# Two transformer layers over 1024 tokens with fp4-rounded gated feed-forward

A Trainium2 kernel in raw Bass, and a series of changes to it. Each change is traced through the code, then its result is given.

The kernel runs `PASSES` = 4 passes of 256 tokens, each pass as two tiles `j` of 128 tokens. SP loads the inputs and weights and stores the results, PE does the matmuls and the transposes into PSUM, ACT and DVE empty PSUM and do most of the elementwise work, and Pool raises variances to the power -0.5 and does part of the fp4 rounding. PSUM banks are handed out by rings that pair a `free_sem` and a `full_sem` per bank, and other dependencies have counted semaphores, such as `ld`, `filled`, `var_ready` and `rstd_ready`. Operands that need precision are kept as a high part that ACT copies and a low part that DVE subtracts; the biases `tok_b`, `ff_b` and `b1_qkv` hold the high part in rows 0 to 31 and the low part in rows 32 to 63 of `bias_parts` and enter PSUM by a matmul with `pick_r`. Layer-norm statistics have one slot per norm `k`, per tile `j` and per `s`, where `s` is 1 only in the last pass.

## The inputs

The reference program's inputs, by name, type and shape:

~~~text
x: float32 [64, 256, 32]
L0_tok_W: float32 [256, 512]
L0_tok_b: float32 [256]
L0_tok_gamma: float32 [256]
L0_tok_beta: float32 [256]
L0_attn_w_qkv: float32 [256, 3072]
L0_attn_w_gates: float32 [256, 16]
L0_attn_w_out: float32 [1024, 256]
L0_ffn_weight: float32 [256, 256]
L0_ffn_aux_weight1: float32 [256, 256]
L0_ffn_aux_weight2: float32 [256, 256]
L0_ffn_bias: float32 [256]
L1_attn_W_qkv: float32 [256, 768]
L1_attn_b_qkv: float32 [768]
L1_attn_W_proj: float32 [256, 256]
L1_attn_b_proj: float32 [256]
L1_ffn_w_gate: float32 [704, 256]
L1_ffn_w_up: float32 [704, 256]
L1_ffn_w_down: float32 [256, 704]
~~~

## The kernel

This version passes the check below. Parts that the changes do not touch are left out, as marked.

~~~python
import numpy as np
import concourse.bass as bass
from concourse import mybir
from contextlib import ExitStack
FP32 = mybir.dt.float32
FP32R = mybir.dt.float32r
BF16 = mybir.dt.bfloat16
U32 = mybir.dt.uint32
ALU = mybir.AluOpType
ACT = mybir.ActivationFunctionType
AX = mybir.AxisListType
P = 128
TOKENS, D = 1024, 256
PAIR = 2 * P
PASSES = TOKENS // PAIR
LAST = PASSES - 1
PATCH = 512
SEQ = 16
KC = D // P
H0, DH0 = 16, 64
INNER = H0 * DH0
SOFTCAP = 50.0
H1, DH1 = 16, 16
REACH = (0, 1, 2, 4, 8)
FF = 704
HALF = FF // 2
FC = -(-FF // P)
BLOCK = 16
EPS = 1e-5
MASKED = -3e38
CAPPED = -100.0
BELOW_ONE = float(np.float32(1 - 2.0 ** -24))
SLOTS = 3
QKVG = 3 * INNER + H0
V_COLS = [(2 * INNER, 6), (2 * INNER + 384, 6), (2 * INNER + 768, 4)]
PARTS = {"qkv0": (0, 512), "qkv1": (512, 1024), "qkv2": (1024, 1536), "qkv3": (1536, 2048),
         "qkv4": (2048, 2816), "qkv5": (2816, QKVG)}
ORDER = {e: order.split() for e, order in {
# ... lines 39 to 110 left out
CONST_COLS = P + 32 + 32 + 2 + P
# ... lines 112 to 121 left out
    def claim(self, pe, i, use):
        b, k = self.at[use, i]
        if k:
            pe.wait_ge(self.free_sem[b], k)
        return self.bank(i, use)
    def filled(self, i, use):
        return self.full_sem[self.at[use, i][0]]
# ... lines 129 to 134 left out
    def read_out(self, eng, i, *uses):
        last = {}
        for use in uses:
            b, k = self.at[use, i]
            last[b] = max(k, last.get(b, 0))
        for b, k in last.items():
            eng.wait_ge(self.free_sem[b], k + 1)
# ... lines 142 to 150 left out
class Steps:
    def __init__(self, eng, sem):
        self.eng, self.sem, self.n = eng, sem, 0
    def done(self, ins):
        ins.then_inc(self.sem, 1)
        self.n += 1
        return ins
    def wait(self):
        self.eng.wait_ge(self.sem, self.n)
def program(nc, x, tok_w, tok_b, tok_gamma, tok_beta, w_qkv, w_gates, w_out, ff_w, ff_a1, ff_a2,
            ff_b, w1_qkv, b1_qkv, w1_proj, b1_proj, w_gate, w_up, w_down, consts, out):
    ctx = ExitStack()
    with ctx:
        def sb(name, shape, dt=FP32):
            return ctx.enter_context(nc.sbuf_tensor(name, shape, dt))
        def sem(name):
            return ctx.enter_context(nc.semaphore(name))
        def floats(buffers):
            return sum(int(np.prod(s[1:])) for _, s, _ in buffers)
        def sharing(*lists):
            made = []
            for buffers in lists:
                with ExitStack() as scope:
                    made += [scope.enter_context(nc.sbuf_tensor(name, shape, dt)) for name, shape, dt in buffers]
            longest = max(lists, key=floats)
            sb("of_" + longest[0][0], [P, floats(longest)])
            return made
        cst = sb("cst", [P, CONST_COLS])
        o = 0
        ident = cst[:, o:o + P]; o += P
        causal = cst[:, o:o + 32]; o += 32
        fenwick = cst[:, o:o + 32]; o += 32
        parity = cst[:, o:o + 2]; o += 2
        pick = cst[0:64, o:o + P]
        rows = sb("rows", [P, 3, D])
        gamma_r, beta_r, bp_r = (rows[:, n, :] for n in range(3))
        bias_parts = sb("bias_parts", [P, 5 * D], FP32R)
        tokb_p, ffb_p, b1_p = bias_parts[0:64, 0:D], bias_parts[0:64, D:2 * D], bias_parts[0:64, 2 * D:5 * D]
        pick_r = sb("pick_r", [P, P], FP32R)
        ident_16 = sb("ident_16", [P, P], BF16)
        fenwick_16 = sb("fenwick_16", [P, 32], BF16)
        minus_half = sb("minus_half", [P, 1])
        tokw_h = sb("tokw_hi", [P, PATCH // P, D], FP32R)
        tokw_l = sb("tokw_lo", [P, PATCH // P, D], FP32R)
        def lists(s):
            small = [(f"{k}{s}", shape, dt) for k, shape, dt in (
                ("n_", [P, 2, D], FP32), ("nT_", [P, 2, KC, P], FP32))]
# ... lines 198 to 219 left out
        with ExitStack() as under:
            wqkv_raw = under.enter_context(nc.sbuf_tensor("wqkv_raw", [P, KC, QKVG], FP32))
# ... lines 222 to 252 left out
        tokw_raw, c1T, probs = sharing([("tokw_raw", [P, KC, PATCH], FP32)], [("c1T", [P, KC, D], FP32)],
                                       [("probs", [P, 2, 2, H0 // 2, 32], FP32)])
        gate_t = sb("gate_t", [P, 2, H0])
        rden = sb("rden", [P, H0])
        fac = sb("fac", [P, H0])
        o_sb = sb("o_sb", [P, INNER])
        oT = sb("oT", [P, INNER // P, P])
        v1_a = sb("v1_a", [P, 2, H1, DH1 + 1])
        qs = sb("qs", [P, 2, 2, 2, FF // BLOCK])
        ln_st = sb("ln_st", [P, 2, 5, 2, 6])
        ln_mv = sb("ln_mv", [P, 2, 5, 2, 2])
        ln_ve = sb("ln_ve", [P, 2, 5, 2])
        ln_rs = sb("ln_rs", [P, 2, 5, 2])
        with ExitStack() as raw_ctx:
            def raw(name, shape):
                return raw_ctx.enter_context(nc.sbuf_tensor(name, shape, FP32))
            wgu_raw = raw("wgu_raw", [P, 2, FC, D])
            wdn_raw = raw("wdn_raw", [P, KC, FF])
            wq_n = [raw(f"wq_n{k}", [P, FF]) for k in range(2)]
            wq_s = [raw(f"wq_s{k}", [P, 2, FF // BLOCK]) for k in range(2)]
            wq_m = raw("wq_m", [P, FF])
# ... lines 274 to 276 left out
        def which(i):
            return int(i == LAST)
        def of(k, i, j=""):
            return (made_b if which(i) else made_a)[f"{k}{'b' if which(i) else 'a'}{j}"]
# ... lines 281 to 287 left out
        psum = ctx.enter_context(nc.psum_tensor("psum", [P, 8, 512], FP32))
# ... lines 289 to 314 left out
                                                       lambda s, i: s in prep_uses or not which(i)))
        late = Ring(psum, (2, 3, 4), full, free, uses(second_uses, lambda s, i: which(i)))
        prep = early
        def ring2(i):
            return late if which(i) else early
        ld = {k: sem("loaded_" + k) for k in
              ("consts", "tokw", "rows", "biases", "tokb", "qkv0", "qkv1", "qkv2", "qkv3", "qkv4", "qkv5",
               "wout", "ffw", "w1", "wproj", "gate", "up", "down")}
        x_loaded = sem("x_loaded")
        filled = {k: sem("filled_" + k) for k in ("minus_half", "raw_rows", "ones", "ones_b", "tables")}
        DIRECT = [f"qkv{p}" for p in range(6)] + ["w1"]
        w_hi = {k: sem("high_" + k) for k in DIRECT}
        w_lo = {k: sem("low_" + k) for k in DIRECT}
        bias_hi = {k: sem("high_" + k) for k in ("tokb", "biases")}
        bias_lo = {k: sem("low_" + k) for k in ("tokb", "biases")}
        prep_hi = {k: sem("high_" + k) for k in ("tok_w", "gate0", "gate1", "up0", "up1")}
        w_scaled = sem("w_scaled")
        w_divided = sem("w_divided")
        w_masked = sem("w_masked")
# ... lines 334 to 338 left out
        LN = [f"{k}_{j}" for k in range(5) for j in range(2)]
# ... lines 340 to 371 left out
        def in_blocks(v):
            return v.rearrange("p (b e) -> p b e", e=BLOCK)
# ... lines 374 to 377 left out
        def _(sp):
            def load_w(k, dst, src, **kw):
                sp.dma_start(dst, src, **kw).then_inc(ld[k], 16)
            def part(k):
                a, b = PARTS[k]
                b = min(b, 3 * INNER)
                load_w(k, wqkv_raw[:, :, a:b], w_qkv[:, a:b].rearrange("(c p) n -> p c n", p=P))
                if k == "qkv5":
                    load_w(k, wqkv_raw[:, :, b:QKVG], w_gates.rearrange("(c p) n -> p c n", p=P))
            def load(i):
                if i:
                    ring1.made(sp, i - 1, "xT0", "xT1")
                sp.dma_start(x_in[:, :, :], x_v[i]).then_inc(x_loaded, 16)
            def store(j):
                def stage(i):
                    ring2(i).read_out(sp, i, f"down_{j}")
                    sp.dma_start(out_v[i][:, j, :], res_(i, j)).then_inc(stored[j], 16)
                return stage
            load_w("consts", cst[:, :], consts)
            load_w("tokw", tokw_raw[:, :, :], tok_w.rearrange("(c p) f -> p c f", p=P))
            load(0)
            load_w("tokb", bias_raw[0:64, 0:D], tok_b.partition_broadcast(64))
            for n_, v in enumerate((tok_gamma, tok_beta, b1_proj)):
                load_w("rows", rows[:, n_, :], v.partition_broadcast(P))
            part("qkv3")
            part("qkv0")
            load_w("biases", bias_raw[0:64, D:2 * D], ff_b.partition_broadcast(64))
            load_w("biases", bias_raw[0:64, 2 * D:5 * D], b1_qkv.partition_broadcast(64))
            part("qkv2")
            part("qkv1")
            part("qkv4")
            part("qkv5")
            whole = FF // P
            for m, (k, v) in enumerate((("gate", w_gate), ("up", w_up))):
                load_w(k, wgu_raw[:, m, 0:whole, :], v[0:whole * P, :].rearrange("(c p) n -> p c n", p=P))
                load_w(k, wgu_raw[0:FF - whole * P, m, whole, :], v[whole * P:FF, :])
                if m == 0:
                    for n_, w in enumerate((ff_w, ff_a1, ff_a2)):
                        load_w("ffw", ffw_raw[:, n_], w.rearrange("(c p) n -> p c n", p=P))
            load_w("down", wdn_raw[:, :, :], w_down.rearrange("(c p) n -> p c n", p=P))
            load_w("w1", w1_raw[:, :, :], w1_qkv.rearrange("(c p) n -> p c n", p=P))
            load_w("wproj", wproj_s[:, :, :], w1_proj.rearrange("(c p) n -> p c n", p=P))
            load(1)
            prep.made(sp, 0, "ffwT", "c1T", "ffc")
            load_w("wout", wout_s[:, :, :], w_out.rearrange("(c p) n -> p c n", p=P))
            run("sp", {"load": load, "store_0": store(0), "store_1": store(1)})
            for j in range(2):
                sp.wait_ge(stored[j], 16 * PASSES)
        @block.gpsimd
        def _(pool):
            nc.gpsimd.memset(minus_half[:, :], -0.5).then_inc(filled["minus_half"], 1)
            pool.wait_ge(filled["minus_half"], 1)
            nc.gpsimd.memset(wgu_raw[FF % P:P, :, FC - 1, :], 0.0).then_inc(filled["raw_rows"], 1)
            pool.wait_ge(filled["raw_rows"], 1)
            nc.gpsimd.memset(v_aug[:, :, :, DH0:DH0 + 1], 1.0).then_inc(filled["ones"], 1)
            nc.gpsimd.memset(v1_a[:, :, :, DH1:DH1 + 1], 1.0).then_inc(filled["ones"], 1)
            def power(k, j):
                def stage(i):
                    s = which(i)
                    pool.wait_ge(var_ready[f"{k}_{j}"], i + 1)
                    nc.gpsimd.tensor_tensor(ln_rs[:, s, k, j:j + 1], ln_ve[:, s, k, j:j + 1], minus_half[:, :],
                                            ALU.pow).then_inc(rstd_ready[f"{k}_{j}"], 1)
                return stage
            def bias_h2(j):
                def stage(i):
                    pool.wait_ge(n_ready[f"3_{j}"], i + 1)
                    if i == 0:
                        pool.wait_ge(ld["rows"], 16 * 3)
                    nc.gpsimd.tensor_tensor(res_(i, j), res_(i, j), bp_r, ALU.add).then_inc(h2_biased[j], 1)
                return stage
            def fp4_divide(n_):
                def stage(i):
                    v, xn, m_, scale, inv = fp4_buffers(n_)
                    pool.wait_ge(w_scaled, n_ + 1)
                    nc.gpsimd.tensor_tensor(in_blocks(xn), in_blocks(v), over_blocks(inv),
                                            ALU.mult).then_inc(w_divided, 1)
                return stage
            def fp4_round(n_):
                def stage(i):
                    v, xn, m_, scale, inv = fp4_buffers(n_)
                    pool.wait_ge(w_magic, n_ + 1)
                    nc.gpsimd.tensor_tensor(xn, xn, m_, ALU.add).then_inc(w_rounding, 1)
                    pool.wait_ge(w_rounding, 2 * n_ + 1)
                    nc.gpsimd.tensor_tensor(xn, xn, m_, ALU.subtract).then_inc(w_rounding, 1)
                    pool.wait_ge(w_rounding, 2 * n_ + 2)
                    nc.gpsimd.tensor_tensor(in_blocks(v), in_blocks(xn), over_blocks(scale),
                                            ALU.mult).then_inc(w_quantised, 1)
                return stage
            def ones_b(i):
                ring1.made(pool, i, *[f"qk{m}" for m in range(8)], *[f"v{j}{g}" for j in range(2) for g in range(3)])
                nc.gpsimd.memset(v1_b[:, :, :, DH1:DH1 + 1], 1.0).then_inc(filled["ones_b"], 1)
            run("pool", {**{f"tok{j}": power(0, j) for j in range(2)}, **{f"tokln{j}": power(1, j) for j in range(2)},
                         **{f"ln{k}_{j}": power(k, j) for k in (2, 3, 4) for j in range(2)},
                         "bias_0": bias_h2(0), "bias_1": bias_h2(1), "ones": ones_b,
                         **{f"divide{n_}": fp4_divide(n_) for n_ in range(8)},
                         **{f"round{n_}": fp4_round(n_) for n_ in range(8)}})
        @block.scalar
        def _(act):
            def copy(dst, src):
                return nc.scalar.activation(dst, src, ACT.Copy)
            def split(k):
                def stage(i):
                    hi, _, raw = split_parts[k]
                    act.wait_ge(ld[k], 32 if k == "qkv5" else 16)
                    copy(hi, raw).then_inc(w_hi[k], 1)
                return stage
            def tables(i):
                act.wait_ge(ld["consts"], 16)
                copy(pick_r[0:64, :], pick)
                act.wait_ge(ld["tokb"], 16)
                copy(tokb_p, bias_raw[0:64, 0:D]).then_inc(bias_hi["tokb"], 1)
            def split_b(i):
                copy(ident_16[:, :], ident)
                copy(fenwick_16[:, :], fenwick).then_inc(filled["tables"], 1)
                act.wait_ge(ld["biases"], 32)
                copy(bias_parts[0:64, D:5 * D], bias_raw[0:64, D:5 * D]).then_inc(bias_hi["biases"], 1)
            def turn_tok(i):
                for c in range(2):
                    b = prep.ready(act, 0, f"tok_w{c}")
                    copy(tokw_h[:, 2 * c:2 * c + 2, :], b.rearrange("p (k n) -> p k n", k=2)).then_inc(
                        prep_hi["tok_w"], 1)
            def out_of_psum(use, dst, after=()):
                def stage(i):
                    prep.made(act, 0, *after)
                    b = prep.ready(act, 0, use)
                    copy(dst, b.rearrange("p (k n) -> p k n", k=KC)).then_inc(prep.emptied(0, use), 1)
                return stage
            def turn_gu(m, w, k):
                def stage(i):
                    for r in range(2):
                        cols = 512 if r == 0 else FF - 512
                        b = prep.ready(act, 0, f"wgu{m}{k}{r}")
                        copy(wgu_h[:, k, m, 512 * r:512 * r + cols], b[:, 0:cols]).then_inc(prep_hi[f"{w}{k}"], 1)
                return stage
            def turn_down(i):
                for g in range(3):
                    b = prep.ready(act, 0, f"wdn{g}").rearrange("p (k n) -> p k n", k=2)
                    if g < 2:
                        copy(wdn[:, 2 * g:2 * g + 2, :], b).then_inc(prep.emptied(0, f"wdn{g}"), 1)
                    else:
                        copy(wdn[:, 4, :], b[:, 0, :])
                        copy(wdn[0:64, 5, :], b[0:64, 1, :]).then_inc(prep.emptied(0, f"wdn{g}"), 1)
            def xT(j):
                def stage(i):
                    ring1.made(act, i if j else i - 1, f"tok{1 - j}")
                    b = ring1.ready(act, i, f"xT{j}")
                    copy(xT_hi[:, :, :], b.rearrange("p (k t) -> p k t", t=P)).then_inc(x_hi, 1)
                return stage
            ON_A = [f"qk{m}" for m in range(8)] + [f"v{j}{g}" for j in range(2) for g in range(3)]
            def aT(i):
                ring1.made(act, i - 1, *ON_A)
                b = ring1.ready(act, i, "aT")
                copy(aT_hi[:, :, :], b.rearrange("p (k t) -> p k t", k=KC)).then_inc(a_hi, 1)
            def qk(m):
                def stage(i):
                    if i == 0:
                        act.wait_ge(bias_lo["tokb"], 1)
                        act.wait_ge(bias_lo["biases"], 1)
                    ring1.made(act, i - 1, "s00", "s01", "s10", "s11")
                    b = ring1.ready(act, i, f"qk{m}")
# ... lines 538 to 540 left out
            def v(j, g):
                def stage(i):
                    heads = V_COLS[g][1]
                    act.wait_ge(filled["ones"], 2)
                    if i:
                        act.wait_ge(mix_done, 2 * (i - 1) + j + 1)
# ... lines 547 to 575 left out
                def stage(i):
                    ring1.made(act, i if j else i - 1, f"out{1 - j}")
                    for g in range(2):
                        b = ring1.ready(act, i, f"oT{j}{g}")
                        copy(oT[:, 4 * g:4 * g + 4, :],
                             b.rearrange("p (k t) -> p k t", t=P)).then_inc(ring1.emptied(i, f"oT{j}{g}"), 1)
                return stage
            def copy_out(use, j, after):
                def stage(i):
                    ring2(i).made(act, kept(i), *after)
                    b = ring2(i).ready(act, i, f"{use}_{j}")
                    copy(of("nT_", i)[:, j], b[:, 0:D].rearrange("p (k t) -> p k t", k=KC)).then_inc(
                        ring2(i).emptied(i, f"{use}_{j}"), 1)
                return stage
            def ffn(j):
                def stage(i):
                    ring2(i).made(act, kept(i), f"down_{j}")
                    b = ring2(i).ready(act, i, f"ffn_{j}")
                    nc.scalar.activation(of("ff_u", i, j)[:, :], b[:, 0:D], ACT.Tanh).then_inc(
                        ring2(i).emptied(i, f"ffn_{j}"), 1)
                return stage
            def high(use, ready, j, after):
                def stage(i):
                    ring2(i).made(act, kept(i), *after)
                    b = ring2(i).ready(act, i, f"{use}_{j}")
                    copy(bT_hi[which(i)][:, :, j * P:(j + 1) * P],
                         b[:, 0:D].rearrange("p (k t) -> p k t", k=KC)).then_inc(ready[j], 1)
                return stage
            def spread(j):
                def stage(i):
                    ring2(i).read_out(act, i, f"qk1_{j}")
                    for e in range(2):
                        last = nc.scalar.activation(of("k1s", i, j)[:, :, e, :], of("qk1T", i, j)[:, 1], ACT.Copy,
                                                    scale=parity[:, e:e + 1])
                    last.then_inc(k1_spread[j], 1)
                return stage
            def val1(j):
                def stage(i):
                    if which(i):
                        act.wait_ge(filled["ones_b"], 1)
                    ring2(i).made(act, kept(i), f"mx1_{j}")
                    b = ring2(i).ready(act, i, f"val1_{j}")
                    copy(v1[which(i)][:, j, :, 0:DH1], b[:, 0:D].rearrange("p (h d) -> p h d", d=DH1)).then_inc(
                        ring2(i).emptied(i, f"val1_{j}"), 1)
                return stage
            def exp1(j):
                def stage(i):
                    ring2(i).read_out(act, i, f"sc1_{j}")
                    s1 = of("s1_", i, j)
                    nc.scalar.activation(s1[:, :, :], s1[:, :, :], ACT.Exp, scale=DH1 ** -0.5).then_inc(exp1_done[j], 1)
                return stage
            def gate(j, g):
                def stage(i):
                    b = ring2(i).ready(act, i, f"g{g}_{j}")
                    nc.scalar.activation(of("tg", i, j)[:, g * HALF:(g + 1) * HALF], b[:, 0:HALF], ACT.Tanh,
                                         scale=0.5).then_inc(tg_ready[j], 1)
                return stage
            def down(j):
                def stage(i):
                    hT = of("hT", i, j)
                    b = ring2(i).ready(act, i, f"hT0_{j}").rearrange("p (k t) -> p k t", t=P)
                    copy(hT[:, 0:4, :], b).then_inc(ring2(i).emptied(i, f"hT0_{j}"), 1)
                    b = ring2(i).ready(act, i, f"hT1_{j}").rearrange("p (k t) -> p k t", t=P)
                    copy(hT[:, 4, :], b[:, 0, :])
                    copy(hT[0:FF % P, 5, :], b[0:FF % P, 1, :]).then_inc(ring2(i).emptied(i, f"hT1_{j}"), 1)
                return stage
            run("act", {
# ... lines 643 to 649 left out
                **{f"turn_{w}{k}": turn_gu(m, w, k) for m, w in enumerate(("gate", "up")) for k in range(KC)},
                "turn_down": turn_down,
                **{s + f"_{j}": f for j in range(2) for s, f in (
                    ("nT", copy_out("nT", j, (f"proj_{j}",))), ("ffn", ffn(j)),
                    ("bT", high("bT", b_hi, j, (f"g1_{j}", f"u1_{j}"))), ("spread", spread(j)), ("val1", val1(j)),
                    ("exp1", exp1(j)), ("o1T", copy_out("o1T", j, ())), ("yT", high("yT", y_hi, j, ())),
                    ("g0", gate(j, 0)), ("g1", gate(j, 1)), ("hT", down(j)))}})
        @block.vector
        def _(dve):
            st = Steps(dve, dve_steps)
            def quantise(v, blocks, m_, s_, then):
                vb = in_blocks(v)
                wide = [v.shape[0], blocks, BLOCK]
                scale, inv = s_[:, 0, 0:blocks], s_[:, 1, 0:blocks]
                st.done(nc.vector.tensor_reduce(scale, vb, AX.X, ALU.max, apply_absolute_value=True))
                st.wait()
                st.done(nc.vector.tensor_scalar(scale, scale, 1.0 / 6.0, 1e-12, ALU.mult, ALU.max))
                st.wait()
                st.done(nc.vector.reciprocal(inv, scale))
                st.wait()
                st.done(nc.vector.scalar_tensor_tensor(out=vb, in0=vb, scalar=BELOW_ONE,
                                                       in1=inv.unsqueeze(2).broadcast_to(wide),
                                                       op0=ALU.mult, op1=ALU.mult))
                st.wait()
                st.done(nc.vector.tensor_scalar(m_.bitcast(U32), v.bitcast(U32), 0x7F800000, None, ALU.bitwise_and))
                st.wait()
                st.done(nc.vector.tensor_scalar(m_, m_, 1.0, 1.5 * 2.0 ** 22, ALU.max, ALU.mult))
                st.wait()
                st.done(nc.vector.tensor_tensor(v, v, m_, ALU.add))
                st.wait()
                st.done(nc.vector.tensor_tensor(v, v, m_, ALU.subtract))
                st.wait()
                nc.vector.tensor_tensor(vb, vb, scale.unsqueeze(2).broadcast_to(wide), ALU.mult).then_inc(then, 1)
            def low(dst, src, hi):
                return nc.vector.tensor_tensor(dst, src, hi.bitcast(FP32), ALU.subtract)
            def split(k):
                def stage(i):
                    hi, lo, raw = split_parts[k]
                    dve.wait_ge(w_hi[k], 1)
                    low(lo, raw, hi).then_inc(w_lo[k], 1)
                return stage
            def split_bias(k, cols):
                def stage(i):
                    dve.wait_ge(bias_hi[k], 1)
                    low(bias_parts[32:64, cols], bias_raw[32:64, cols],
                        bias_parts[32:64, cols]).then_inc(bias_lo[k], 1)
                return stage
            def turn_tok(i):
                for c in range(2):
                    dve.wait_ge(prep_hi["tok_w"], c + 1)
                    low(tokw_l[:, 2 * c:2 * c + 2, :], prep.bank(0, f"tok_w{c}").rearrange("p (k n) -> p k n", k=2),
                        tokw_h[:, 2 * c:2 * c + 2, :]).then_inc(prep.emptied(0, f"tok_w{c}"), 1)
            def fp4_scale(n_):
                def stage(i):
                    k = FP4_PARTS[n_][0]
                    v, xn, m_, scale, inv = fp4_buffers(n_)
                    dve.wait_ge(ld[k], 16 if k == "down" else 32)
                    dve.wait_ge(filled["raw_rows"], 1)
                    if n_ >= 2:
                        dve.wait_ge(w_quantised, n_ - 1)
                    st.done(nc.vector.tensor_reduce(scale, in_blocks(v), AX.X, ALU.max, apply_absolute_value=True))
                    st.wait()
                    st.done(nc.vector.tensor_scalar(scale, scale, 1.0 / 6.0, 1e-12, ALU.mult, ALU.max))
                    st.wait()
                    st.done(nc.vector.reciprocal(inv, scale))
                    st.wait()
                    nc.vector.tensor_scalar(inv, inv, BELOW_ONE, None, ALU.mult).then_inc(w_scaled, 1)
                return stage
            def fp4_magic(n_):
# ... lines 719 to 729 left out
                def stage(i):
                    for r in range(2):
                        cols = 512 if r == 0 else FF - 512
                        dve.wait_ge(prep_hi[f"{w}{k}"], r + 1)
                        low(wgu_l[:, k, m, 512 * r:512 * r + cols], prep.bank(0, f"wgu{m}{k}{r}")[:, 0:cols],
                            wgu_h[:, k, m, 512 * r:512 * r + cols]).then_inc(prep.emptied(0, f"wgu{m}{k}{r}"), 1)
                return stage
            def ln_stats(k, j, i, src):
                s = which(i)
                st.done(nc.vector.bn_stats(ln_st[:, s, k, j, :], src))
                st.wait()
                nc.vector.nop(nofuse=True)
                st.done(nc.vector.bn_aggr(ln_mv[:, s, k, j, :], ln_st[:, s, k, j, :]))
                st.wait()
                nc.vector.tensor_scalar(ln_ve[:, s, k, j:j + 1], ln_mv[:, s, k, j, 1:2], EPS, None, ALU.add).then_inc(
                    var_ready[f"{k}_{j}"], 1)
            def ln_apply(i, k, j, dst, src):
                s = which(i)
                dve.wait_ge(rstd_ready[f"{k}_{j}"], i + 1)
                nc.vector.tensor_scalar(dst, src, ln_mv[:, s, k, j, 0:1], ln_rs[:, s, k, j:j + 1],
                                        ALU.subtract, ALU.mult).then_inc(n_ready[f"{k}_{j}"], 1)
            def xT(j):
                def stage(i):
                    dve.wait_ge(x_hi, 2 * i + j + 1)
                    low(xT_lo[:, :, :], ring1.bank(i, f"xT{j}").rearrange("p (k t) -> p k t", t=P),
                        xT_hi[:, :, :]).then_inc(ring1.emptied(i, f"xT{j}"), 1)
                return stage
            def tokA(j):
                def stage(i):
                    b = ring1.ready(dve, i, f"tok{j}")
                    ln_stats(0, j, i, b[:, 0:D])
                return stage
            def tokB(j):
                def stage(i):
                    dve.wait_ge(var_ready[f"0_{j}"], i + 1)
                    if i == 0:
                        dve.wait_ge(ld["rows"], 16 * 3)
                    if i >= SLOTS:
                        dve.wait_ge(stored[j], 16 * (i - SLOTS + 1))
# ... lines 769 to 772 left out
            def tokC(j):
                def stage(i):
                    ring1.read_out(dve, i, f"tok{j}")
                    dve.wait_ge(rstd_ready[f"0_{j}"], i + 1)
                    nc.vector.scalar_tensor_tensor(
                        out=res_(i, j), in0=res_(i, j), scalar=ln_rs[:, which(i), 0, j:j + 1], in1=beta_r,
                        op0=ALU.mult, op1=ALU.add).then_inc(h_ready[j], 1)
                    dve.wait_ge(h_ready[j], i + 1)
                    ln_stats(1, j, i, res_(i, j))
                return stage
            def ln1(j):
                def stage(i):
                    ring1.made(dve, i - 1, "aT")
                    ln_apply(i, 1, j, n0[:, j, :], res_(i, j))
# ... lines 787 to 791 left out
            def qk(m):
                def stage(i):
                    if i == 0:
                        dve.wait_ge(bias_hi["tokb"], 1)
                        dve.wait_ge(bias_hi["biases"], 1)
                        dve.wait_ge(bias_lo["tokb"], 1)
                        dve.wait_ge(bias_lo["biases"], 1)
                    ring1.made(dve, i - 1, "s00", "s01", "s10", "s11")
                    b = ring1.ready(dve, i, f"qk{m}")
# ... lines 801 to 803 left out
            def mask(j):
                def stage(i):
                    ring1.read_out(dve, i, f"s{j}0", f"s{j}1")
                    t = tanh_s[:, :, :, :].rearrange("p e c q -> p (e c) q")
                    if i == 0:
                        dve.wait_ge(ld["consts"], 16)
                    nc.vector.tensor_tensor(t, t, causal.unsqueeze(1).broadcast_to([P, H0, 32]),
                                            ALU.add).then_inc(masked, 1)
                return stage
            def mix(j):
                def stage(i):
# ... lines 815 to 821 left out
                    st.done(nc.vector.reciprocal(rden[:, 12:16], a4[:, :, DH0]))
                    st.wait()
                    st.done(nc.vector.tensor_tensor(fac[:, :], gate_t[:, j, :], rden[:, :], ALU.mult))
                    st.wait()
                    for g in range(3):
                        n_h = 6 if g < 2 else 4
# ... lines 828 to 834 left out
            def out_(j):
                def stage(i):
                    dve.wait_ge(n_ready[f"1_{j}"], i + 1)
                    b = ring1.ready(dve, i, f"out{j}")
                    nc.vector.tensor_tensor(res_(i, j), b[:, 0:D], res_(i, j),
                                            ALU.add).then_inc(ring1.emptied(i, f"out{j}"), 1)
                return stage
            def ln2(j):
                def stage(i):
                    ring1.read_out(dve, i, f"out{j}")
                    ln_stats(2, j, i, res_(i, j))
# ... lines 846 to 868 left out
                def stage(i):
                    ln_apply(i, 3, j, of("n_", i)[:, j, :], res_(i, j))
                return stage
            def low_b(use, hi, j):
                def stage(i):
                    dve.wait_ge(hi[j], i + 1)
                    low(bT_lo[which(i)][:, :, j * P:(j + 1) * P],
                        ring2(i).bank(i, f"{use}_{j}")[:, 0:D].rearrange("p (k t) -> p k t", k=KC),
                        bT_hi[which(i)][:, :, j * P:(j + 1) * P]).then_inc(ring2(i).emptied(i, f"{use}_{j}"), 1)
                return stage
            def turn1(j):
                def stage(i):
                    ring2(i).made(dve, kept(i), f"hT0_{j}", f"hT1_{j}")
                    b = ring2(i).ready(dve, i, f"qk1_{j}")
                    nc.vector.transpose(of("qk1T", i, j)[:, :, :, :].rearrange("p s b t -> p (s b t)"),
                                        b[:, :]).then_inc(ring2(i).emptied(i, f"qk1_{j}"), 1)
# ... lines 885 to 897 left out
                def stage(i):
                    dve.wait_ge(exp1_done[j], i + 1)
                    nc.vector.transpose(p1T(i, j).rearrange("p h q -> p (h q)"),
                                        of("s1_", i, j)[:, :, :].rearrange("p h k -> p (h k)")).then_inc(
                                            p1_ready[j], 1)
# ... lines 903 to 923 left out
                def stage(i):
                    n = of("n_", i)[:, j, :]
                    ln_apply(i, 4, j, n, res_(i, j))
                    dve.wait_ge(n_ready[f"4_{j}"], i + 1)
                    quantise(n, D // BLOCK, of("qm", i, j)[:, 0:D], qs[:, which(i), j], y_ready[j])
                return stage
            def silu(j, g):
                def stage(i):
# ... lines 932 to 936 left out
                    nc.vector.scalar_tensor_tensor(
                        out=qm[:, cols], in0=of("tg", i, j)[:, cols], scalar=1.0,
                        in1=ring2(i).bank(i, f"g{g}_{j}")[:, 0:HALF],
                        op0=ALU.add, op1=ALU.mult).then_inc(ring2(i).emptied(i, f"g{g}_{j}"), 1)
                    ring2(i).read_out(dve, i, f"g{g}_{j}")
                    b = ring2(i).ready(dve, i, f"u{g}_{j}")
# ... lines 943 to 947 left out
                def stage(i):
                    ring2(i).read_out(dve, i, f"u0_{j}", f"u1_{j}")
                    quantise(of("hh", i, j)[:, :], FF // BLOCK, of("qm", i, j)[:, :], qs[:, which(i), j],
                             hq_ready[j])
                return stage
            def down(j):
                def stage(i):
                    b = ring2(i).ready(dve, i, f"down_{j}")
                    nc.vector.tensor_tensor(res_(i, j), b[:, 0:D], res_(i, j), ALU.add).then_inc(
                        ring2(i).emptied(i, f"down_{j}"), 1)
                return stage
# ... lines 959 to 974 left out
        def _(pe):
            def mm(o_, a, b, first, last):
                return nc.tensor.matmul(o_, a, b, start=first, stop=last)
            def mm3(o_, a_hi, a_lo, b_hi, b_lo, chunks, begun=False):
                for c in range(chunks):
                    mm(o_, a_hi(c), b_hi(c), c == 0 and not begun, False)
                    mm(o_, a_hi(c), b_lo(c), False, False)
                    last = mm(o_, a_lo(c), b_hi(c), False, c == chunks - 1)
                return last
            def turn_tok(i):
                pe.wait_ge(ld["consts"], 16)
                pe.wait_ge(ld["tokw"], 16)
                for g in range(2):
                    b = prep.claim(pe, 0, f"tok_w{g}")
                    for k in range(2):
                        for c in range(KC):
                            last = nc.tensor.transpose(b[:, k * D + c * P:k * D + (c + 1) * P],
                                                       tokw_raw[:, c, (2 * g + k) * P:(2 * g + k + 1) * P], ident)
                    last.then_inc(prep.filled(0, f"tok_w{g}"), 1)
            def turn_ff(i):
                pe.wait_ge(ld["ffw"], 16 * 3)
                b = prep.claim(pe, 0, "ffwT")
                for k in range(KC):
# ... lines 998 to 1038 left out
            def tiles(j):
                return slice(j * P, (j + 1) * P)
            def xT(j):
                def stage(i):
                    pe.wait_ge(ld["consts"], 16)
                    pe.wait_ge(x_loaded, 16 * (i + 1))
                    b = ring1.claim(pe, i, f"xT{j}")
                    for k in range(PATCH // P):
                        last = nc.tensor.transpose(b[:, k * P:(k + 1) * P], x_in[:, j, k * P:(k + 1) * P], ident)
                    last.then_inc(ring1.filled(i, f"xT{j}"), 1)
                return stage
            def tok(j):
                def stage(i):
                    if i == 0:
                        prep.read_out(pe, 0, "tok_w0", "tok_w1")
                        pe.wait_ge(bias_lo["tokb"], 1)
                    b = ring1.claim(pe, i, f"tok{j}")[:, 0:D]
                    ring1.read_out(pe, i, f"xT{j}")
                    mm(b, pick_r[0:64, :], tokb_p, True, False)
                    mm3(b, lambda c: xT_hi[:, c, :], lambda c: xT_lo[:, c, :], lambda c: tokw_h[:, c, :],
                        lambda c: tokw_l[:, c, :], PATCH // P, begun=True).then_inc(ring1.filled(i, f"tok{j}"), 1)
                return stage
            def aT(i):
                for j in range(2):
                    pe.wait_ge(n_ready[f"1_{j}"], i + 1)
                b = ring1.claim(pe, i, "aT")
                for j in range(2):
                    for k in range(KC):
# ... lines 1067 to 1134 left out
            def out_(j):
                def stage(i):
                    if i == 0:
                        pe.wait_ge(ld["wout"], 16)
                    b = ring1.claim(pe, i, f"out{j}")
                    ring1.read_out(pe, i, f"oT{j}0", f"oT{j}1")
# ... lines 1141 to 1143 left out
                return stage
            def turned(use, ready, j, first=False):
                def stage(i):
                    pe.wait_ge(ready, i + 1)
# ... lines 1148 to 1152 left out
                    last.then_inc(ring2(i).filled(i, f"{use}_{j}"), 1)
                return stage
            def ffn(j):
                def stage(i):
                    if i == 0:
                        prep.read_out(pe, 0, "ffc")
                        pe.wait_ge(bias_lo["biases"], 1)
                    ring2(i).read_out(pe, i, f"nT_{j}")
                    b = ring2(i).claim(pe, i, f"ffn_{j}")[:, 0:D]
                    mm(b, pick_r[0:64, :], ffb_p, True, False)
                    for c in range(KC):
                        last = mm(b, of("nT_", i)[:, j, c, :], ffc[:, c, :], False, c == KC - 1)
                    last.then_inc(ring2(i).filled(i, f"ffn_{j}"), 1)
                return stage
            def proj(j):
                def stage(i):
                    if i == 0:
                        pe.wait_ge(ld["wproj"], 16)
                    ring2(i).read_out(pe, i, f"o1T_{j}")
                    b = ring2(i).claim(pe, i, f"proj_{j}")
# ... lines 1173 to 1176 left out
            def qkv1(j):
                def stage(i):
                    s = which(i)
                    ring2(i).read_out(pe, i, f"bT_{j}")
                    if i == 0:
                        pe.wait_ge(w_lo["w1"], 1)
                        pe.wait_ge(bias_lo["biases"], 1)
                    for use, w in ((f"qk1_{j}", slice(0, 2 * D)), (f"val1_{j}", slice(2 * D, 3 * D))):
                        o_ = ring2(i).claim(pe, i, use)[:, 0:w.stop - w.start]
                        mm(o_, pick_r[0:64, :], b1_p[:, w], True, False)
                        mm3(o_, lambda c: bT_hi[s][:, c, tiles(j)], lambda c: bT_lo[s][:, c, tiles(j)],
                            lambda c: w1_h[:, c, w], lambda c: w1_l[:, c, w], KC,
                            begun=True).then_inc(ring2(i).filled(i, use), 1)
                return stage
            def scores1(j):
                def stage(i):
                    qk1T, k1s = of("qk1T", i, j), of("k1s", i, j)
                    if i == 0:
                        pe.wait_ge(filled["tables"], 1)
                    b = ring2(i).claim(pe, i, f"sc1_{j}")
                    pe.wait_ge(k1_spread[j], i + 1)
# ... lines 1198 to 1206 left out
            def mix1(j):
                def stage(i):
                    if i == 0:
                        pe.wait_ge(filled["ones"], 2)
                    pe.wait_ge(p1_ready[j], i + 1)
                    ring2(i).read_out(pe, i, f"val1_{j}")
# ... lines 1213 to 1221 left out
                def stage(i):
                    ring2(i).read_out(pe, i, f"mx1_{j}")
                    b = ring2(i).claim(pe, i, f"o1T_{j}")
                    for k in range(KC):
                        last = nc.tensor.transpose(b[:, k * P:(k + 1) * P], of("n_", i)[:, j, k * P:(k + 1) * P], ident)
                    last.then_inc(ring2(i).filled(i, f"o1T_{j}"), 1)
# ... lines 1228 to 1252 left out
            def down(j):
                def stage(i):
                    if i == 0:
                        prep.read_out(pe, 0, "wdn0", "wdn1", "wdn2")
                    b = ring2(i).claim(pe, i, f"down_{j}")
                    ring2(i).read_out(pe, i, f"hT0_{j}", f"hT1_{j}")
                    for c in range(FC):
                        w = min(P, FF - c * P)
                        last = mm(b[:, 0:D], of("hT", i, j)[0:w, c, :], wdn[0:w, c, :], c == 0, c == FC - 1)
                    last.then_inc(ring2(i).filled(i, f"down_{j}"), 1)
                return stage
# ... lines 1264 to 1276 left out
_INS = ['x', 'L0_tok_W', 'L0_tok_b', 'L0_tok_gamma', 'L0_tok_beta', 'L0_attn_w_qkv', 'L0_attn_w_gates',
# ... lines 1278 to 1280 left out
def kernel(**inputs):
# ... lines 1282 to 1286 left out
    for name in _INS + ["consts"]:
# ... lines 1288 to 1291 left out
        args.append(nc.dram_tensor(f"in_{name}_dram", a.shape, _mybir.dt.from_np(a.dtype), kind="ExternalInput").ap())
    args.append(nc.dram_tensor("out_0_dram", (TOKENS, D), _mybir.dt.float32, kind="ExternalOutput").ap())
# ... lines 1294 to 1297 left out
~~~

## The check

Each version is built for the chip and then run in the instruction-level simulator with its race detector on. The run must end, and the outputs must be finite and agree with the reference within bounds. A version can fail by a data race (a PSUM bank conflict among them), a semaphore race, a deadlock, NaN or inf, wrong values, a read of memory that it has not written, or a refusal by the build. The simulator fills memory that was never written with NaN and refuses most reads of bytes that still belong to an earlier tile.

## Change 1, to the kernel above

This one passes the check and is taken as given; some later changes start from it.

~~~diff
--- before.py
+++ after.py
@@ -181,11 +181,11 @@
         causal = cst[:, o:o + 32]; o += 32
         fenwick = cst[:, o:o + 32]; o += 32
         parity = cst[:, o:o + 2]; o += 2
-        pick = cst[0:64, o:o + P]
+        pick = cst[:, o:o + P]
         rows = sb("rows", [P, 3, D])
         gamma_r, beta_r, bp_r = (rows[:, n, :] for n in range(3))
         bias_parts = sb("bias_parts", [P, 5 * D], FP32R)
-        tokb_p, ffb_p, b1_p = bias_parts[0:64, 0:D], bias_parts[0:64, D:2 * D], bias_parts[0:64, 2 * D:5 * D]
+        tokb_p, ffb_p, b1_p = bias_parts[:, 0:D], bias_parts[:, D:2 * D], bias_parts[:, 2 * D:5 * D]
         pick_r = sb("pick_r", [P, P], FP32R)
         ident_16 = sb("ident_16", [P, P], BF16)
         fenwick_16 = sb("fenwick_16", [P, 32], BF16)
@@ -321,7 +321,7 @@
               ("consts", "tokw", "rows", "biases", "tokb", "qkv0", "qkv1", "qkv2", "qkv3", "qkv4", "qkv5",
                "wout", "ffw", "w1", "wproj", "gate", "up", "down")}
         x_loaded = sem("x_loaded")
-        filled = {k: sem("filled_" + k) for k in ("minus_half", "raw_rows", "ones", "ones_b", "tables")}
+        filled = {k: sem("filled_" + k) for k in ("minus_half", "raw_rows", "ones", "ones_b", "tables", "bias_rows")}
         DIRECT = [f"qkv{p}" for p in range(6)] + ["w1"]
         w_hi = {k: sem("high_" + k) for k in DIRECT}
         w_lo = {k: sem("low_" + k) for k in DIRECT}
@@ -396,13 +396,14 @@
             load_w("consts", cst[:, :], consts)
             load_w("tokw", tokw_raw[:, :, :], tok_w.rearrange("(c p) f -> p c f", p=P))
             load(0)
-            load_w("tokb", bias_raw[0:64, 0:D], tok_b.partition_broadcast(64))
+            sp.wait_ge(filled["bias_rows"], 2)
+            load_w("tokb", bias_raw[0:64:32, 0:D], tok_b.partition_broadcast(2))
             for n_, v in enumerate((tok_gamma, tok_beta, b1_proj)):
                 load_w("rows", rows[:, n_, :], v.partition_broadcast(P))
             part("qkv3")
             part("qkv0")
-            load_w("biases", bias_raw[0:64, D:2 * D], ff_b.partition_broadcast(64))
-            load_w("biases", bias_raw[0:64, 2 * D:5 * D], b1_qkv.partition_broadcast(64))
+            load_w("biases", bias_raw[0:64:32, D:2 * D], ff_b.partition_broadcast(2))
+            load_w("biases", bias_raw[0:64:32, 2 * D:5 * D], b1_qkv.partition_broadcast(2))
             part("qkv2")
             part("qkv1")
             part("qkv4")
@@ -483,9 +484,9 @@
                 return stage
             def tables(i):
                 act.wait_ge(ld["consts"], 16)
-                copy(pick_r[0:64, :], pick)
+                copy(pick_r[:, :], pick)
                 act.wait_ge(ld["tokb"], 16)
-                copy(tokb_p, bias_raw[0:64, 0:D]).then_inc(bias_hi["tokb"], 1)
+                copy(bias_parts[0:64, 0:D], bias_raw[0:64, 0:D]).then_inc(bias_hi["tokb"], 1)
             def split_b(i):
                 copy(ident_16[:, :], ident)
                 copy(fenwick_16[:, :], fenwick).then_inc(filled["tables"], 1)
@@ -656,6 +657,8 @@
                     ("g0", gate(j, 0)), ("g1", gate(j, 1)), ("hT", down(j)))}})
         @block.vector
         def _(dve):
+            nc.vector.memset(bias_raw[0:64, :], 0.0).then_inc(filled["bias_rows"], 1)
+            nc.vector.memset(bias_parts[64:128, :].bitcast(FP32), 0.0).then_inc(filled["bias_rows"], 1)
             st = Steps(dve, dve_steps)
             def quantise(v, blocks, m_, s_, then):
                 vb = in_blocks(v)
@@ -1052,9 +1055,10 @@
                     if i == 0:
                         prep.read_out(pe, 0, "tok_w0", "tok_w1")
                         pe.wait_ge(bias_lo["tokb"], 1)
+                        pe.wait_ge(filled["bias_rows"], 2)
                     b = ring1.claim(pe, i, f"tok{j}")[:, 0:D]
                     ring1.read_out(pe, i, f"xT{j}")
-                    mm(b, pick_r[0:64, :], tokb_p, True, False)
+                    mm(b, pick_r[:, :], tokb_p, True, False)
                     mm3(b, lambda c: xT_hi[:, c, :], lambda c: xT_lo[:, c, :], lambda c: tokw_h[:, c, :],
                         lambda c: tokw_l[:, c, :], PATCH // P, begun=True).then_inc(ring1.filled(i, f"tok{j}"), 1)
                 return stage
@@ -1159,7 +1163,7 @@
                         pe.wait_ge(bias_lo["biases"], 1)
                     ring2(i).read_out(pe, i, f"nT_{j}")
                     b = ring2(i).claim(pe, i, f"ffn_{j}")[:, 0:D]
-                    mm(b, pick_r[0:64, :], ffb_p, True, False)
+                    mm(b, pick_r[:, :], ffb_p, True, False)
                     for c in range(KC):
                         last = mm(b, of("nT_", i)[:, j, c, :], ffc[:, c, :], False, c == KC - 1)
                     last.then_inc(ring2(i).filled(i, f"ffn_{j}"), 1)
@@ -1183,7 +1187,7 @@
                         pe.wait_ge(bias_lo["biases"], 1)
                     for use, w in ((f"qk1_{j}", slice(0, 2 * D)), (f"val1_{j}", slice(2 * D, 3 * D))):
                         o_ = ring2(i).claim(pe, i, use)[:, 0:w.stop - w.start]
-                        mm(o_, pick_r[0:64, :], b1_p[:, w], True, False)
+                        mm(o_, pick_r[:, :], b1_p[:, w], True, False)
                         mm3(o_, lambda c: bT_hi[s][:, c, tiles(j)], lambda c: bT_lo[s][:, c, tiles(j)],
                             lambda c: w1_h[:, c, w], lambda c: w1_l[:, c, w], KC,
                             begun=True).then_inc(ring2(i).filled(i, use), 1)
~~~

## Change 2, on top of change 1

~~~diff
--- before.py
+++ after.py
@@ -397,13 +397,15 @@
             load_w("tokw", tokw_raw[:, :, :], tok_w.rearrange("(c p) f -> p c f", p=P))
             load(0)
             sp.wait_ge(filled["bias_rows"], 2)
-            load_w("tokb", bias_raw[0:64:32, 0:D], tok_b.partition_broadcast(2))
+            for row in (0, 32):
+                load_w("tokb", bias_raw[row:row + 1, 0:D], tok_b.partition_broadcast(1))
             for n_, v in enumerate((tok_gamma, tok_beta, b1_proj)):
                 load_w("rows", rows[:, n_, :], v.partition_broadcast(P))
             part("qkv3")
             part("qkv0")
-            load_w("biases", bias_raw[0:64:32, D:2 * D], ff_b.partition_broadcast(2))
-            load_w("biases", bias_raw[0:64:32, 2 * D:5 * D], b1_qkv.partition_broadcast(2))
+            for row in (0, 32):
+                load_w("biases", bias_raw[row:row + 1, D:2 * D], ff_b.partition_broadcast(1))
+                load_w("biases", bias_raw[row:row + 1, 2 * D:5 * D], b1_qkv.partition_broadcast(1))
             part("qkv2")
             part("qkv1")
             part("qkv4")
@@ -426,6 +428,8 @@
                 sp.wait_ge(stored[j], 16 * PASSES)
         @block.gpsimd
         def _(pool):
+            nc.gpsimd.memset(bias_raw[0:64, :], 0.0).then_inc(filled["bias_rows"], 1)
+            nc.gpsimd.memset(bias_parts[64:128, :].bitcast(FP32), 0.0).then_inc(filled["bias_rows"], 1)
             nc.gpsimd.memset(minus_half[:, :], -0.5).then_inc(filled["minus_half"], 1)
             pool.wait_ge(filled["minus_half"], 1)
             nc.gpsimd.memset(wgu_raw[FF % P:P, :, FC - 1, :], 0.0).then_inc(filled["raw_rows"], 1)
@@ -485,12 +489,12 @@
             def tables(i):
                 act.wait_ge(ld["consts"], 16)
                 copy(pick_r[:, :], pick)
-                act.wait_ge(ld["tokb"], 16)
+                act.wait_ge(ld["tokb"], 32)
                 copy(bias_parts[0:64, 0:D], bias_raw[0:64, 0:D]).then_inc(bias_hi["tokb"], 1)
             def split_b(i):
                 copy(ident_16[:, :], ident)
                 copy(fenwick_16[:, :], fenwick).then_inc(filled["tables"], 1)
-                act.wait_ge(ld["biases"], 32)
+                act.wait_ge(ld["biases"], 64)
                 copy(bias_parts[0:64, D:5 * D], bias_raw[0:64, D:5 * D]).then_inc(bias_hi["biases"], 1)
             def turn_tok(i):
                 for c in range(2):
@@ -657,8 +661,6 @@
                     ("g0", gate(j, 0)), ("g1", gate(j, 1)), ("hT", down(j)))}})
         @block.vector
         def _(dve):
-            nc.vector.memset(bias_raw[0:64, :], 0.0).then_inc(filled["bias_rows"], 1)
-            nc.vector.memset(bias_parts[64:128, :].bitcast(FP32), 0.0).then_inc(filled["bias_rows"], 1)
             st = Steps(dve, dve_steps)
             def quantise(v, blocks, m_, s_, then):
                 vb = in_blocks(v)
~~~

This change replaces each strided two-row bias load by two single-row loads, raises the waits on `ld["tokb"]` and `ld["biases"]` to 32 and 64, and moves the two zeroing memsets to GpSimd. Two things are to be checked: whether each raised wait equals the total its loads add, and whether the moved memsets finish before any access to `bias_raw` and `bias_parts` that depends on them.

`load_w` adds 16 to `ld[k]` per call. The loops over rows 0 and 32 call it twice for `"tokb"`, giving 32, and four times for `"biases"`, giving 64, the values that `tables` and `split_b` wait for. SP waits for 2 on `filled["bias_rows"]` before its first load into `bias_raw`, and PE waits for 2 before its first 128-row bias matmul, so both follow the memsets.

No Pool line waits for `filled["bias_rows"]`. Core k serves partitions 16k to 16k + 15 of an instruction, taken here as counted from its first partition. The memset of `bias_parts[64:128, :]` starts at partition 64 and spans 64 partitions, so Q7 cores 0 to 3 serve it, core 0 taking partitions 64 to 79. The next instruction, the memset of `minus_half`, spans 128 partitions, and there core 4 takes 64 to 79.

The Trainium skill's GPSIMD Engine Reference states that consecutive Pool instructions do not hold the cores back from each other. Core 4 has no share in the `bias_parts` memset, so it can write those partitions while core 0 is still filling 1280 columns there. The existing memset from partition `FF % P` = 64 stands between two waits; this one has none, and two cores write the same sixteen partitions unordered.

Verdict: it fails with a data race.

Result: the version failed with a data race.

~~~text
RaceCondition: Serialization hazard (Pool instruction with Q7 core 0 writing SBUF partitions 64-79 then Pool instruction with Q7 core 4 writing SBUF partitions 64-79): the earlier instruction is Pool instruction #6 and engine Pool is only synchronized with Pool instructions through #4 when the current instruction issues; two Q7 cores both reading, or both writing, the same 16 SBUF partitions at the same time can corrupt data and hang the Pool engine (seen on trn2 hardware). Make the Pool engine wait for the earlier instruction's completion before it issues the current one.
Earlier instruction:
I-114 :  PL Memset out=[dt.float32@bias_parts_set+81920:[[1280, 64], [1, 1280]]] mode=Const constant=0  update:S[filled_bias_rows]++1
Current instruction:
[cut]
~~~

## Change 3, to the kernel above

~~~diff
--- before.py
+++ after.py
@@ -259,9 +259,9 @@
         oT = sb("oT", [P, INNER // P, P])
         v1_a = sb("v1_a", [P, 2, H1, DH1 + 1])
         qs = sb("qs", [P, 2, 2, 2, FF // BLOCK])
-        ln_st = sb("ln_st", [P, 2, 5, 2, 6])
+        ln_st = sb("ln_st", [P, 2, 5, 2, 9])
         ln_mv = sb("ln_mv", [P, 2, 5, 2, 2])
-        ln_ve = sb("ln_ve", [P, 2, 5, 2])
+        ln_ve = sb("ln_ve", [P, 2])
         ln_rs = sb("ln_rs", [P, 2, 5, 2])
         with ExitStack() as raw_ctx:
             def raw(name, shape):
@@ -435,7 +435,7 @@
                 def stage(i):
                     s = which(i)
                     pool.wait_ge(var_ready[f"{k}_{j}"], i + 1)
-                    nc.gpsimd.tensor_tensor(ln_rs[:, s, k, j:j + 1], ln_ve[:, s, k, j:j + 1], minus_half[:, :],
+                    nc.gpsimd.tensor_tensor(ln_rs[:, s, k, j:j + 1], ln_mv[:, s, k, j, 1:2], minus_half[:, :],
                                             ALU.pow).then_inc(rstd_ready[f"{k}_{j}"], 1)
                 return stage
             def bias_h2(j):
@@ -657,6 +657,7 @@
         @block.vector
         def _(dve):
             st = Steps(dve, dve_steps)
+            hasattr_done = []
             def quantise(v, blocks, m_, s_, then):
                 vb = in_blocks(v)
                 wide = [v.shape[0], blocks, BLOCK]
@@ -736,12 +737,15 @@
                 return stage
             def ln_stats(k, j, i, src):
                 s = which(i)
-                st.done(nc.vector.bn_stats(ln_st[:, s, k, j, :], src))
+                if not hasattr_done:
+                    hasattr_done.append(1)
+                    st.done(nc.vector.memset(ln_st[:, :, :, :, 6:8], 0.0))
+                    st.done(nc.vector.memset(ln_st[:, :, :, :, 8:9], EPS * D))
+                st.wait()
+                st.done(nc.vector.bn_stats(ln_st[:, s, k, j, 0:6], src))
                 st.wait()
                 nc.vector.nop(nofuse=True)
-                st.done(nc.vector.bn_aggr(ln_mv[:, s, k, j, :], ln_st[:, s, k, j, :]))
-                st.wait()
-                nc.vector.tensor_scalar(ln_ve[:, s, k, j:j + 1], ln_mv[:, s, k, j, 1:2], EPS, None, ALU.add).then_inc(
+                nc.vector.bn_aggr(ln_mv[:, s, k, j, :], ln_st[:, s, k, j, :]).then_inc(
                     var_ready[f"{k}_{j}"], 1)
             def ln_apply(i, k, j, dst, src):
                 s = which(i)
~~~

This change drops the separate addition of `EPS` into `ln_ve`, appends a constant third group to `ln_st` for `bn_aggr` to include, and lets `power` read the variance from `ln_mv`. Two things are to be checked: whether `bn_aggr` over the group 0, 0, `EPS * D` leaves the mean unchanged and adds exactly `EPS` to the variance, and whether every access to `ln_st` and `ln_mv` remains ordered.

`bn_stats` fills columns 0 to 5 of its slot for a row of D = 256 values; the three added columns fit two groups of three there, each a count, a mean and a summed squared deviation. `ln_mv` receives the mean in column 0 and the variance in column 1. Read so, the appended group is count 0, mean 0 and summed squared deviation `EPS * D`. A count of 0 carries no weight in the mean and leaves the total at 256. The variance therefore grows by `EPS * D` / 256 = `EPS`, which the dropped `tensor_scalar` used to add.

The two memsets stand in the first `ln_stats` emitted, and `st.wait()` follows them, so columns 6 to 8 of every slot are written before any `bn_aggr`. `bn_stats` writes only `0:6`.

`bn_aggr` raises `var_ready`; `power` waits for `i + 1`, reads `ln_mv` and raises `rstd_ready`; `ln_apply` and `tokC` wait for that `i + 1` on DVE. They use pass `i`'s values, so DVE already runs them before pass `i + 1` overwrites the slot. Both readers whose ordering the change alters, `bn_aggr` of `ln_st` and Pool of `ln_mv`, have then finished.

Verdict: it passes the check.

Result: the version passed the check.

## Change 4, to the kernel above

~~~diff
--- before.py
+++ after.py
@@ -181,7 +181,7 @@
         causal = cst[:, o:o + 32]; o += 32
         fenwick = cst[:, o:o + 32]; o += 32
         parity = cst[:, o:o + 2]; o += 2
-        pick = cst[0:64, o:o + P]
+        pick = cst[:, o:o + P]
         rows = sb("rows", [P, 3, D])
         gamma_r, beta_r, bp_r = (rows[:, n, :] for n in range(3))
         bias_parts = sb("bias_parts", [P, 5 * D], FP32R)
@@ -321,7 +321,7 @@
               ("consts", "tokw", "rows", "biases", "tokb", "qkv0", "qkv1", "qkv2", "qkv3", "qkv4", "qkv5",
                "wout", "ffw", "w1", "wproj", "gate", "up", "down")}
         x_loaded = sem("x_loaded")
-        filled = {k: sem("filled_" + k) for k in ("minus_half", "raw_rows", "ones", "ones_b", "tables")}
+        filled = {k: sem("filled_" + k) for k in ("minus_half", "raw_rows", "ones", "ones_b", "tables", "bias_rows")}
         DIRECT = [f"qkv{p}" for p in range(6)] + ["w1"]
         w_hi = {k: sem("high_" + k) for k in DIRECT}
         w_lo = {k: sem("low_" + k) for k in DIRECT}
@@ -401,8 +401,9 @@
                 load_w("rows", rows[:, n_, :], v.partition_broadcast(P))
             part("qkv3")
             part("qkv0")
-            load_w("biases", bias_raw[0:64, D:2 * D], ff_b.partition_broadcast(64))
-            load_w("biases", bias_raw[0:64, 2 * D:5 * D], b1_qkv.partition_broadcast(64))
+            for row in (0, 32):
+                load_w("biases", bias_raw[row:row + 1, D:2 * D], ff_b.partition_broadcast(1))
+                load_w("biases", bias_raw[row:row + 1, 2 * D:5 * D], b1_qkv.partition_broadcast(1))
             part("qkv2")
             part("qkv1")
             part("qkv4")
@@ -483,13 +484,13 @@
                 return stage
             def tables(i):
                 act.wait_ge(ld["consts"], 16)
-                copy(pick_r[0:64, :], pick)
-                act.wait_ge(ld["tokb"], 16)
-                copy(tokb_p, bias_raw[0:64, 0:D]).then_inc(bias_hi["tokb"], 1)
+                copy(pick_r[:, :], pick)
+                act.wait_ge(ld["tokb"], 32)
+                copy(bias_parts[0:64, 0:D], bias_raw[0:64, 0:D]).then_inc(bias_hi["tokb"], 1)
             def split_b(i):
                 copy(ident_16[:, :], ident)
                 copy(fenwick_16[:, :], fenwick).then_inc(filled["tables"], 1)
-                act.wait_ge(ld["biases"], 32)
+                act.wait_ge(ld["biases"], 64)
                 copy(bias_parts[0:64, D:5 * D], bias_raw[0:64, D:5 * D]).then_inc(bias_hi["biases"], 1)
             def turn_tok(i):
                 for c in range(2):
@@ -656,6 +657,8 @@
                     ("g0", gate(j, 0)), ("g1", gate(j, 1)), ("hT", down(j)))}})
         @block.vector
         def _(dve):
+            nc.vector.memset(bias_raw[0:64, :], 0.0).then_inc(filled["bias_rows"], 1)
+            nc.vector.memset(bias_parts[64:128, :].bitcast(FP32), 0.0).then_inc(filled["bias_rows"], 1)
             st = Steps(dve, dve_steps)
             def quantise(v, blocks, m_, s_, then):
                 vb = in_blocks(v)
~~~

This change loads `ff_b` and `b1_qkv` into rows 0 and 32 only, adds two vector memsets, widens the copy into `pick_r`, and raises the waits in `tables` and `split_b` to 32 and 64. Two things are to be checked: whether the loads counted by `ld["tokb"]` and `ld["biases"]` reach those values, and whether the memset of `bias_raw` is ordered before the loads into it.

`load_w` adds 16 to `ld[k]` per call. `"biases"` is loaded by four calls, two per row, which gives the 64 that `split_b` waits for. `"tokb"` is still loaded by one call, `load_w("tokb", bias_raw[0:64, 0:D], tok_b.partition_broadcast(64))`, so `ld["tokb"]` ends at 16 and `act.wait_ge(ld["tokb"], 32)` in `tables` is never satisfied. That is one fault.

DVE's first instruction zeroes `bias_raw[0:64, :]` and raises `filled["bias_rows"]`, but no engine waits on that semaphore. SP starts the loads of `cst`, `tokw_raw` and `x_in` without a wait, since `load(0)` skips its own under `if i:`, and then issues the `"tokb"` load into rows 0 to 63, columns 0 to 255, of the same buffer. Two writers on two queues have nothing between them; a memset that lands second wipes `tok_b`.

This race is met first. The load is SP's fourth DMA with no wait before it, while ACT's stuck wait becomes a deadlock only when every engine has run out of work.

Verdict: it fails with a data race.

Result: the version failed with a data race.

~~~text
RaceCondition: Single-core race (core 0)
WRITE(bias_raw) without proper synchronization with prior op WRITE(bias_raw) which is DVE instruction #1, but this WRITE is only synchronized with DVE instructions through #0. The current op is SDMA packets on HWDGE queue of SP (qSPDynamicHW) engines 0,1,2,3,4,5,6,7,8,9,10,11,12,13,14,15 (#3 on engine 0).
Prior Instruction I-914 : DVE Memset out=[dt.float32@bias_raw_set:[[1280, 64], [1, 1280]]] mode=Const constant=0  update:S[filled_bias_rows]++1
Current Instruction I-55 :  SP DMACopy out=[dt.float32@bias_raw_set:[[1280, 64], [1, 256]]] in=[dt.float32@in_L0_tok_b_dram_set:[[0, 64], [1, 256]]] queue=qSPDynamicHW mode=Copy oob_is_err=True cce_op=AluOpType.bypass single_packet=False ant_dge_precooked=False  update:S[loaded_tokb]+=16
~~~

## Change 5, on top of change 1

~~~diff
--- before.py
+++ after.py
@@ -397,13 +397,15 @@
             load_w("tokw", tokw_raw[:, :, :], tok_w.rearrange("(c p) f -> p c f", p=P))
             load(0)
             sp.wait_ge(filled["bias_rows"], 2)
-            load_w("tokb", bias_raw[0:64:32, 0:D], tok_b.partition_broadcast(2))
+            for row in (0, 32):
+                load_w("tokb", bias_raw[row:row + 1, 0:D], tok_b.partition_broadcast(1))
             for n_, v in enumerate((tok_gamma, tok_beta, b1_proj)):
                 load_w("rows", rows[:, n_, :], v.partition_broadcast(P))
             part("qkv3")
             part("qkv0")
-            load_w("biases", bias_raw[0:64:32, D:2 * D], ff_b.partition_broadcast(2))
-            load_w("biases", bias_raw[0:64:32, 2 * D:5 * D], b1_qkv.partition_broadcast(2))
+            for row in (0, 32):
+                load_w("biases", bias_raw[row:row + 1, D:2 * D], ff_b.partition_broadcast(1))
+                load_w("biases", bias_raw[row:row + 1, 2 * D:5 * D], b1_qkv.partition_broadcast(1))
             part("qkv2")
             part("qkv1")
             part("qkv4")
@@ -485,12 +487,12 @@
             def tables(i):
                 act.wait_ge(ld["consts"], 16)
                 copy(pick_r[:, :], pick)
-                act.wait_ge(ld["tokb"], 16)
+                act.wait_ge(ld["tokb"], 32)
                 copy(bias_parts[0:64, 0:D], bias_raw[0:64, 0:D]).then_inc(bias_hi["tokb"], 1)
             def split_b(i):
                 copy(ident_16[:, :], ident)
                 copy(fenwick_16[:, :], fenwick).then_inc(filled["tables"], 1)
-                act.wait_ge(ld["biases"], 32)
+                act.wait_ge(ld["biases"], 64)
                 copy(bias_parts[0:64, D:5 * D], bias_raw[0:64, D:5 * D]).then_inc(bias_hi["biases"], 1)
             def turn_tok(i):
                 for c in range(2):
~~~

This change replaces each strided two-row bias load by two single-row loads at rows 0 and 32, and raises the waits on `ld["tokb"]` and `ld["biases"]` to 32 and 64. Two things are to be checked: whether each raised wait equals the total its loads add, and whether the single-row loads fill the same parts of `bias_raw`, after its memset, as the strided ones did.

`load_w` adds 16 per DMA. For `"tokb"` the loop over rows 0 and 32 issues two DMAs, 32 in all, and `tables` waits for 32. For `"biases"` it issues two DMAs per row, 64 in all, and `split_b` waits for 64. DMAs of one name share a semaphore and can be in flight together; the Trainium skill's page DMA: Bandwidth & Descriptors states that only the full count shows that all data has landed. Both waits ask for the sum of all their loads.

The slice `0:64:32` names rows 0 and 32, and `row:row + 1` for the same two values names them one at a time, over the same columns `0:D`, `D:2 * D` and `2 * D:5 * D`. No two loads share an element.

All six loads follow `sp.wait_ge(filled["bias_rows"], 2)` in SP's stream, and the two DVE memsets, which wait for nothing, add 1 each. None of the six is dispatched before the zeros are in place. Rows 1 to 31 and 33 to 63 stay zero, so ACT copies the same contents as in the version it starts from.

Verdict: it passes the check.

Result: the version passed the check.
